# A change to a kernel

A Trainium2 kernel in raw Bass. Each change is traced through the code before it is run; then its result is given, and at the end why.

## The kernel

This version passes the check below. Parts that the changes do not touch are left out, as marked.

~~~python
import concourse.bass as bass
from concourse import mybir
from contextlib import ExitStack
def gat_rgcn_kernel(nc, dst_cols, src_cols, type_cols, dst_units, xT, x, weights, a, bias, b_gate, counts_dram, out):
    f32 = mybir.dt.float32
    f32r = mybir.dt.float32r
    bf16 = mybir.dt.bfloat16
    f16 = mybir.dt.float16
    i32 = mybir.dt.int32
    i16 = mybir.dt.int16
    ALU = mybir.AluOpType
    ACT = mybir.ActivationFunctionType
    X = mybir.AxisListType.X
    ds = bass.ds
    N, D = x.shape
    P = 128
    KT = D // P
    NT = -(-N // P)
    NP = NT * P
    H2 = D // 2
    R = counts_dram.shape[0]
    EPS = 1e-5
    SLOPE = 0.1
    FLT_MAX = 3.4028234e38
    TILES = dst_cols.shape[1]
    BODY = 5
    ALL_TILES = -(-TILES // BODY) * BODY
    STARTS = ALL_TILES - BODY + 1
    LOOP_END = STARTS * (ALL_TILES // BODY)
    SUB = 2
    UNITS = dst_units.shape[0]
    WIN = P // R
    WINDOWS = NP // WIN
    PER = P // WIN
    CODES = NT * R
    SPLIT = NP // 2
    NE = N + N % 2
    NCOL = [(0, 320), (320, NE - 320)]
    PART_S = (NT + 1) // 2
    RING = 4
    RING_A = 3
    STEPS = R + 1
    ITEMS = 1 + 2 * KT
    GB = 3
    SUMS = 2 * KT
    def rows(t):
        return P if t < NT - 1 else N - P * (NT - 1)
    C_dram = nc.dram_tensor("C_dram", (R, NT, P, NP), f32, kind="Internal").ap()
    edges_dram = nc.dram_tensor("edges_dram", (2, NP), f32, kind="Internal").ap()
    ctx = ExitStack()
    with ctx:
        def sem(name):
            return ctx.enter_context(nc.semaphore(name))
        def sb(name, shape, dt, where=ctx):
            return where.enter_context(nc.sbuf_tensor(name, shape, dt))
        M_hi = [sb("M_hi0", [P, KT, NP], f32r)]
        M_lo = [sb("M_lo0", [P, KT, NP], f32r)]
        w_ring = sb("w_raw", [P, RING, H2], f32)
        w_raw = [w_ring[:, b, :] for b in range(RING)]
# ... lines 60 to 71 left out
        h_sum = sb("h_sum", [P, NT, 2], f32)
        h_sq = sb("h_sq", [P, NT], f32)
        h_neg_mean = sb("h_neg_mean", [P, NT], f32)
        y_sum = sb("y_sum", [P, NT], f32)
        y_sq = sb("y_sq", [P, NT], f32)
        neg_mean = sb("neg_mean", [P, NT], f32)
        dots = sb("dots", [P, 4 * NT], f32)
        root_of = dots[:, 0:2]
        root_part = dots[:, 2:4]
        root_bits = dots[:, 4:6].bitcast(i32)
        spare_col = dots[:, 6:8]
        key = sb("key", [P, ALL_TILES], f32)
        table = sb("table", [P, NP], f16)
        ident = ident_r[:, :].bitcast(f32)
        ones = ones_r[:, :].bitcast(f32)
        pick = pick_r[:, :].bitcast(f32)
        with ExitStack() as first:
            xT_raw = sb("xT_raw", [P, KT, N], f32, first)
            iota_i = sb("iota_i", [P, NP], i32, first)
            h_raw = sb("h_raw", [P, NT, H2], f32, first)
        M1 = sb("M1", [P, 2, KT, NP], f32r)
        M_lo.append(M1[:, 0, :, :])
        M_hi.append(M1[:, 1, :, :])
        h_parts = M1[:, :, :, :].rearrange("p s a b -> p s (a b)").rearrange("p s (l t n) -> p (s l) t n", l=2, t=NT)
        def h_part(low, half, t, p=P):
            return h_parts[0:p, 2 * half + low, t, :]
        with ExitStack() as early:
            oh_s = sb("oh_s", [P, ALL_TILES * P], bf16, early)
            Cst = [None, sb("Cst1", [P, NT, R, P], f32r, early)]
            Cst[0] = sb("Cst0", [P, NT, R, P], f32r, early)
            lohi_row = sb("lohi_row", [1, WINDOWS], i32, early)
            zeros = sb("zeros", [P, P], bf16, early)
# ... lines 104 to 110 left out
                part_col = sb("part_col", [P, 1], f32, setup)
                win_edge = sb("win_edge", [P, 2], f32, setup)
# ... lines 113 to 121 left out
            hot = sb("hot", [P, BODY * NP], bf16, early)
# ... lines 123 to 131 left out
                col_sum = sb("col_sum", [P, NP], f32, agg)
                col_parts = sb("col_parts", [P, 2, NP], f32r, agg)
                x1_lo = sb("x1_lo", [P, NT, D], f32r, agg)
            with ExitStack() as elu:
                gt = [sb(f"gt{b}", [P, D], f32, elu) for b in range(2)]
                et = [sb(f"et{b}", [P, D], f32, elu) for b in range(2)]
            xf = sb("xf", [P, NT, D], f32, late)
            last_raw = [sb(f"last_raw{k}", [P, H2], f32, late) for k in range(KT)]
            space2 = sb("space2", [P, NT * D - KT * H2], f32, late)
            u = sb("u", [P, NT, D], f32, late)
            z = sb("z", [P, NT, D], f32, late)
            x1_hi = sb("x1_hi", [P, NT, D], f32r, late)
        hots_in = [hot[:, :], w_ring[:, :, :].rearrange("p b n -> p (b n)").bitcast(bf16)[:, 0:BODY * NP]]
        def one_hot(w, s, c0=0, c=NP):
            return hots_in[w % 2][:, s * NP + c0:s * NP + c0 + c]
        edge_rows = table[0:2, :].bitcast(f32)
        g_parts = [m[:, :, :].rearrange("p a b -> p (a b)") for m in (M_hi[0], M_lo[0])]
        def last_w(low, k):
            return g_parts[low][:, k * H2:(k + 1) * H2]
        ps = ctx.enter_context(nc.psum_tensor("ps", [P, 8 * H2], f32))
        def bank(b, p=P, c0=0, c=H2):
            return ps[0:p, b * H2 + c0:b * H2 + c0 + c]
        def pair(b, p=P):
            return ps[0:p, 2 * b * H2:2 * (b + 1) * H2]
        def xw_bank(t):
            return t if t < NT - 1 else 7
        SUM_BANK = 7
        SUM_COLS = [(0, PART_S * P), (PART_S * P, NP)]
        sum_rows = al_bc[0:2, 0:PART_S * P]
        def turn_bank(j, part):
            return 6 if (j, part) == (NT - 1, 1) else 4
        def turn_blocks(part):
            return (0, PART_S) if part == 0 else (PART_S, NT)
        def hp_pair(t):
            return (0, 1, 2, 3, 2)[t]
        def x1T_pair(t):
            return (1, 0, 1, 3, 2)[t]
# ... lines 169 to 180 left out
        pool_consts = sem("pool_consts")
# ... lines 182 to 192 left out
        window_copied = sem("window_copied")
# ... lines 194 to 254 left out
        SEG_Z = 2
        SEG_U = 4
        SEG_G = SEG_U + 2 * STEPS
        def chunk_rows(n, k):
            block = n // 2 if n < SEG_Z else STEPS + 2 if n < SEG_U else n // 2 - 1
            return block * D + k * P, (n % 2) * H2
        def used_before(n):
            return n * (KT - 1)
        def filled(n):
            return n * NT + NT
        def last_bank(t):
            return 5 + t if t < GB else t - GB
        Q = H2 // 2
        AHEAD = 5
        SPREAD = 8
        DOTS_AHEAD = 7
        WARM = 7
        TILEWISE = [(k, t) for t in range(NT) for k in range(AHEAD, KT)]
        def items(w):
            return TILEWISE[len(TILEWISE) * w // SPREAD:len(TILEWISE) * (w + 1) // SPREAD] if w < SPREAD else []
        def tile_w(t):
            return [w for w in range(SPREAD) if (KT - 1, t) in items(w)][0]
        DRAINS = [(t, piece) for t in range(NT) for piece in range(3)]
        DRAIN_FROM = tile_w(0) + 1
        def drains(w):
            n = 2 * (w - DRAIN_FROM) - 1
            return DRAINS[max(n, 0):max(n + 2, 0)]
        AL_W = DRAIN_FROM + len(DRAINS) // 2 + 1
        E_W, MULT_W = [], []
# ... lines 284 to 286 left out
        def hp_w(j):
            return MULT_W[j] + 3 if j < NT - 2 else WINDOWS
        TWINS = AL_W + 2
        def window_bank(w):
            return 2 if w >= TWINS and (WINDOWS - w) % 2 == 0 else 5
        def last_in_pair(w):
            return max([v for v in range(w) if window_bank(v) == window_bank(w)], default=-1)
        PE_ENGINE, DVE_ENGINE = mybir.EngineType.PE, mybir.EngineType.DVE
        def window_range(engine, w):
            why = "a start and a count of passes over the edge list, worked out above"
            return nc.values_load(lohi_row[0:1, w:w + 1], engines=(engine,), min_val=0, max_val=LOOP_END - 1,
                                  skip_runtime_bounds_check_because=why)
        block = ctx.enter_context(nc.Block())
        @block.sync
        def _(sp):
            def load_chunk(n, k, at=None, first=False):
                if not first:
                    sp.wait_ge(w_lo_done, 8 * n + k - RING + 1)
                r0, c0 = at or chunk_rows(n, k)
                sp.dma_start(w_raw[k % RING][:, :], weights[ds(r0, P), c0:c0 + H2]).then_inc(raw_here[k % RING], 16)
            def load_ahead(n, last=False):
                for k in range(KT):
                    if k < KT - RING:
                        load_chunk(n, k + RING)
                    elif not last:
                        load_chunk(n + 1, k + RING - KT)
            def flush(j):
                sp.wait_ge(window_copied, PER * (j + 1) + 1)
                for m in range(NT):
                    sp.dma_start(C_dram[:, m, :, j * P:(j + 1) * P].rearrange("r p n -> p r n"),
                                 Cst[j % 2][:, m, :, :].bitcast(f32)).then_inc(flushed[j], 16)
            def load_counts(i):
                sp.dma_start(C_hi[:, :, :].bitcast(f32), C_dram[ds(i, 1), :, :, :].rearrange("o m p n -> p (o m) n"))\
                  .then_inc(c_here, 16)
            for k in range(KT):
                load_chunk(0, k, first=k < RING)
                if k > 0:
                    sp.dma_start(xT_raw[:, k, :], xT[k * P:(k + 1) * P, :]).then_inc(xT_here[k], 16)
                if k == RING - 1:
                    sp.dma_start(units_i[:, :], dst_units).then_inc(edges_here, 16)
# ... lines 327 to 338 left out
            for t in range(NT):
                even = P if t < NT - 1 else rows(t) // 16 * 16
                sp.dma_start(u[0:even, t, :], x[t * P:t * P + even, :]).then_inc(x_here[t], 16)
                if even < rows(t):
                    sp.dma_start(u[even:rows(t), t, :], x[t * P + even:N, :]).then_inc(x_here[t], 16)
            sp.wait_ge(window_copied, WINDOWS + 1)
            for k in range(RING):
                load_chunk(SEG_Z, k)
# ... lines 347 to 365 left out
            def step_loads(i, odd, last):
                for h in range(2):
# ... lines 368 to 370 left out
                    if h == 1:
                        sp.wait_ge(edges_read, i + 1)
                        sp.dma_start(edges_dram[1 - odd, :].rearrange("(b n) -> b n", b=2), edge_rows).then_inc(edges_stored, 16)
                    for k in range(RING):
                        load_chunk(n + 1, k, at=((i + 1 + h) * D + k * P, (1 - h) * H2))
# ... lines 376 to 390 left out
            for k in range(KT):
                r0, c0 = chunk_rows(SEG_G + 1, k)
                sp.dma_start(last_raw[k][:, :], weights[ds(r0, P), c0:c0 + H2]).then_inc(last_here[k], 16)
                if k % 2 == 1:
                    load_chunk(SEG_G, RING + k // 2)
            for t in range(NT - 1):
                sp.wait_ge(y2_done, t + 1)
                sp.dma_start(out[t * P:(t + 1) * P, :], u[:, t, :]).then_inc(out_done, 16)
            even = rows(NT - 1) // 16 * 16
            for half in range(2):
                c = slice(half * H2, (half + 1) * H2)
                sp.wait_ge(y2_done, NT + half)
                sp.dma_start(out[P * (NT - 1):P * (NT - 1) + even, c], u[0:even, NT - 1, c]).then_inc(out_done, 16)
            sp.wait_ge(out_done, 16 * (NT + 3))
        @block.gpsimd
        def _(pool):
            pool.iota(iota_i[:, :], pattern=[[1, CODES], [P // 2, WIN]], base=0, channel_multiplier=0).then_inc(pool_consts, 1)
            pool.iota(part_col[:, :], pattern=[[0, 1]], base=0, channel_multiplier=1,
                      allow_small_or_imprecise_dtypes=True).then_inc(pool_consts, 1)
            pool.iota(iota_s[:, :], pattern=[[1, P]], base=0, channel_multiplier=0,
                      allow_small_or_imprecise_dtypes=True).then_inc(pool_consts, 1)
            pool.iota(iota_up[:, :, :], pattern=[[1, SUB], [SUB, UNITS]], base=1, channel_multiplier=0,
                      allow_small_or_imprecise_dtypes=True).then_inc(pool_consts, 1)
            pool.iota(iota_down[:, :, :], pattern=[[-1, SUB], [-SUB, UNITS]], base=1000, channel_multiplier=0,
                      allow_small_or_imprecise_dtypes=True).then_inc(pool_consts, 1)
            pool.iota(iota_body[:, :], pattern=[[BODY, ALL_TILES // BODY]], base=0, channel_multiplier=0,
                      allow_small_or_imprecise_dtypes=True).then_inc(pool_consts, 1)
            def split_chunk(n, k):
                pool.wait_ge(w_hi_done, 8 * n + k + 1)
                pool.tensor_tensor(w_lo[k % RING][:, :], w_raw[k % RING][:, :], w_hi[k % RING][:, :].bitcast(f32),
                                   ALU.subtract).then_inc(w_lo_done, 1)
            def last_chunk(k):
                pool.wait_ge(last_hi_done, k + 1)
                pool.tensor_tensor(last_w(1, k), last_raw[k][:, :], last_w(0, k).bitcast(f32),
                                   ALU.subtract).then_inc(last_lo_done, 1)
            def split_ahead(n, last=False):
                for k in range(KT):
                    if k < KT - RING:
                        split_chunk(n, k + RING)
                    elif not last:
                        split_chunk(n + 1, k + RING - KT)
            pool.wait_ge(window_counted, WINDOWS)
            for k in range(RING):
                split_chunk(SEG_Z, k)
            def x1_low(t):
                pool.wait_ge(x1_hi_done, t + 1)
                pool.tensor_tensor(x1_lo[0:rows(t), t, :], u[0:rows(t), t, :], x1_hi[0:rows(t), t, :].bitcast(f32),
                                   ALU.subtract).then_inc(x1_lo_done, 1)
# ... lines 439 to 455 left out
            split_ahead(SEG_U + 2 * R)
            pool.wait_ge(g_drained, ITEMS + ITEMS * R)
            for k in range(KT):
                split_chunk(SEG_U + 2 * R + 1 + (k + RING) // KT, (k + RING) % KT)
# ... lines 460 to 475 left out
        def _(act):
            act.dma_start(xT_raw[:, 0, :], xT[0:P, :]).then_inc(xT_here[0], 16)
            act.sem_inc(window_copied, 1)
            def split_chunk(n, k, first=False):
                act.wait_ge(raw_here[k % RING], 32 * n + 16 * (k // RING) + 16)
                if not first:
                    m, j = (n, k - RING) if k >= RING else (n - 1, k + KT - RING)
                    if j == KT - 1:
                        act.wait_ge(u_ready, filled(m))
                    else:
                        act.wait_ge(w_used, used_before(m) + j + 1)
                nc.scalar.copy(w_hi[k % RING][:, :], w_raw[k % RING][:, :]).then_inc(w_hi_done, 1)
            def split_ahead(n, last=False):
                for k in range(KT):
                    if k < KT - RING:
                        split_chunk(n, k + RING)
                    elif not last:
                        split_chunk(n + 1, k + RING - KT)
            for k in range(KT):
# ... lines 495 to 498 left out
                act.wait_ge(xT_here[k], 16)
                nc.scalar.copy(M_hi[0][:, k, 0:N], xT_raw[:, k, :]).then_inc(xT_hi_done, 1)
            for k in range(RING - 1):
                split_chunk(1, k)
            def copy_h(half, t):
                act.wait_ge(u_ready, NT * half + t + 1)
                if half == 1 and t > 0:
                    act.wait_ge(dot_done, 2 * t)
                nc.scalar.copy(h_part(0, half, t, rows(t)), bank(xw_bank(t), rows(t))).then_inc(h_hi_done, 1)
                if half == 0:
                    nc.scalar.copy(h_raw[0:rows(t), t, :], bank(xw_bank(t), rows(t))).then_inc(u_drained, 1)
            for t in range(NT):
                copy_h(0, t)
            for k in range(RING - 1, KT):
                split_chunk(1, k)
            def copy_window(w):
                j, v = divmod(w, PER)
                act.wait_ge(window_counted, w + 1)
                if v == 0 and j >= 2:
                    act.wait_ge(flushed[j - 2], 16 * NT)
                    act.wait_ge(turned, 2 * (j - 1))
                nc.scalar.copy(Cst[j % 2][:, :, :, v * WIN:(v + 1) * WIN].rearrange("p m r d -> p (m r) d")
                               .rearrange("p (b q) d -> p b q d", b=2),
                               ps[:, window_bank(w) * H2:(window_bank(w) + 2) * H2]
                               .rearrange("p (b n) -> p b n", b=2)[:, :, 0:SPLIT]
                               .rearrange("p b (q d) -> p b q d", d=WIN)).then_inc(window_copied, 1)
            def copy_summed(j, part):
                m0, m1 = turn_blocks(part)
                act.wait_ge(summed, 2 * j + part + 1)
                act.wait_ge(turned, 2 * j + part)
                nc.scalar.copy(all_r[:, 0:(m1 - m0) * P], bank(turn_bank(j, part), c=(m1 - m0) * P)).then_inc(summed_read, 1)
            def copy_turned(j, part):
                m0, m1 = turn_blocks(part)
                act.wait_ge(turned, 2 * j + part + 1)
                if j >= RING_A:
                    act.wait_ge(att_done, j - RING_A + 1)
                nc.scalar.copy(att16[:, j % RING_A, m0 * P:m1 * P], bank(turn_bank(j, part), c=(m1 - m0) * P)).then_inc(turned_read, 1)
            def add_ar(j):
                act.wait_ge(al_copied, 1)
                if j >= 2:
                    act.wait_ge(attT_lo_done, j - 1)
                nc.scalar.activation(tmp[j % 2][:, :], al_bc[:, :], ACT.Identity, bias=alr[:, NT + j:NT + j + 1])\
                  .then_inc(sum_done, 1)
            def exp_e(j):
                act.wait_ge(leaky_done, j + 1)
                nc.scalar.activation(tmp[j % 2][:, :], tmp[j % 2][:, :], ACT.Exp, scale=-1.0).then_inc(exp_done, 1)
            def att_high(j):
                act.wait_ge(att_done, j + 1)
                nc.scalar.copy(M_hi[0][:, j, :], tmp[j % 2][:, :]).then_inc(attT_hi_done, 1)
            for w in range(WINDOWS):
                copy_window(w)
# ... lines 550 to 558 left out
                if w == AL_W + 2:
                    act.wait_ge(al_ready, 1)
                    nc.scalar.copy(al_bc[:, :].rearrange("p (b n) -> p b n", b=2),
                                   pair(0).rearrange("p (b n) -> p b n", b=2)[:, :, 0:SPLIT]).then_inc(al_copied, 1)
                for j in range(NT):
                    if w == E_W[j]:
# ... lines 565 to 578 left out
            def exp_relu(t):
                act.wait_ge(hp_ready, t + 1)
                if t == 0:
                    act.wait_ge(rowsum_done, 1)
                if t >= 2:
                    act.wait_ge(y_done, t - 1)
                    act.wait_ge(y_sq_done, t - 1)
                s = rowsum[0:rows(t), t:t + 1]
                nc.scalar.activation(et[t % 2][0:rows(t), :], pair(hp_pair(t), rows(t)), ACT.Exp, scale=s).then_inc(elu_exp, 1)
                nc.scalar.activation(gt[t % 2][0:rows(t), :], pair(hp_pair(t), rows(t)), ACT.Relu, scale=s).then_inc(hp_read, 1)
            def square(t):
                r = slice(0, rows(t))
                act.wait_ge(y_done, t + 1)
                nc.scalar.activation(et[t % 2][r, :], u[r, t, :], ACT.Square, bias=neg_mean[r, t:t + 1],
                                     accum_out=y_sq[r, t:t + 1]).then_inc(y_sq_done, 1)
            act.wait_ge(eps_set, 1)
            def std(t0, t1):
                act.wait_ge(y_sq_done, t1)
                nc.scalar.activation(rstd[:, t0:t1], y_sq[:, t0:t1], ACT.Sqrt, bias=eps_col[:, :], scale=1.0 / D).then_inc(std_done, 1)
            def x1T_high(t):
                act.wait_ge(x1T_ready, t + 1)
                nc.scalar.copy(M_hi[0][:, :, t * P:t * P + rows(t)],
                               pair(x1T_pair(t)).rearrange("p (k n) -> p k n", k=KT)[:, :, 0:rows(t)]).then_inc(x1T_hi_done, 1)
# ... lines 602 to 619 left out
            def x1_high(t):
                nc.scalar.copy(x1_hi[0:rows(t), t, :], u[0:rows(t), t, :]).then_inc(x1_hi_done, 1)
            x1_high(0)
            split_chunk(SEG_Z, RING)
# ... lines 624 to 633 left out
            def sums_high(i, odd, half):
                for e in range(half * SUMS // 2, (half + 1) * SUMS // 2):
                    c0, cn = NCOL[e % 2]
                    act.wait_ge(g_ready, ITEMS * i + e + 2)
                    nc.scalar.copy(M_hi[1 - odd][:, e // 2, c0:c0 + cn], bank(5 + (e + 1) % GB, c=cn)).then_inc(sum_hi_done, 1)
            def step_work(i, odd):
                for half in range(2):
                    split_ahead(2 * i + SEG_U + half)
                    sums_high(i, odd, half)
# ... lines 643 to 645 left out
            def last_chunk(k):
                act.wait_ge(last_here[k], 16)
                if k == 0:
                    act.wait_ge(u_ready, filled(SEG_G - 1))
                nc.scalar.copy(last_w(0, k), last_raw[k][:, :]).then_inc(last_hi_done, 1)
            def tanh(t):
                nc.scalar.activation(u[0:rows(t), t, :], u[0:rows(t), t, :], ACT.Tanh).then_inc(tanh_done, 1)
            def turned_u(t, kh):
                act.wait_ge(uT_ready, kh * NT + t + 1)
                nc.scalar.copy(M_hi[1][:, 4 * kh:4 * kh + 4, t * P:t * P + rows(t)],
                               bank(5 + (kh * NT + t) % GB).rearrange("p (k n) -> p k n", k=4)[:, :, 0:rows(t)])\
                  .then_inc(uT_hi_done, 1)
# ... lines 658 to 705 left out
        def _(dve):
            steps = [0]
            def step(ins):
                steps[0] += 1
                ins.then_inc(dve_step, 1)
                dve.wait_ge(dve_step, steps[0])
# ... lines 712 to 714 left out
            dve.sem_inc(edges_back, 16)
            v.memset(ones, 1.0).then_inc(ones_set, 1)
            v.memset(pick[:, 0:3:2], 0.0)
            v.memset(pick[:, 1:2], 1.0)
            v.memset(zeros[:, :], 0.0)
            v.memset(eps_col[:, :], EPS).then_inc(eps_set, 1)
            v.memset(mv[:, :, :], 1.0)
            v.memset(scale[0][:, :], 1.0)
            v.memset(src_h[:, :, :], 0.0)
            v.memset(key[:, :], -1.0)
            v.memset(y_sq[:, :], 1.0)
            step(v.memset(dots[:, :], 0.0))
            dve.wait_ge(pool_consts, 6)
            v.tensor_scalar(table[:, :], iota_i[:, :], 1.0 / (P // 2), None, ALU.mult)
            v.tensor_scalar(ident_r[:, :], iota_s[:, :], part_col[:, :], None, ALU.is_equal)
            v.tensor_scalar(win_edge[:, 0:1], part_col[:, :], float(WIN), None, ALU.mult)
            step(v.tensor_scalar(win_edge[:, 1:2], part_col[:, :], float(WIN), float(WIN - 1), ALU.mult, ALU.add))
            def split_low(n, k):
                dve.wait_ge(w_hi_done, 8 * n + k + 1)
                v.tensor_tensor(w_lo[k % RING][:, :], w_raw[k % RING][:, :], w_hi[k % RING][:, :].bitcast(f32),
                                ALU.subtract).then_inc(w_lo_done, 1)
            def one_hots(c):
                t0, t1 = ALL_TILES * c // KT, ALL_TILES * (c + 1) // KT
                n = t1 - t0
                v.tensor_tensor(oh_s[:, t0 * P:t1 * P].rearrange("p (t a b) -> p t a b", a=P // 2, b=2),
                                iota_s[:, :].rearrange("p (a b) -> p a b", b=2).unsqueeze(1).broadcast_to([P, n, P // 2, 2]),
                                src_h[:, t0:t1, :].unsqueeze(2).broadcast_to([P, n, P // 2, 2]), ALU.is_equal).then_inc(oh_done, 1)
            def lows(k):
                dve.wait_ge(xT_hi_done, k + 1)
                v.tensor_tensor(M_lo[0][:, k, 0:N], xT_raw[:, k, :], M_hi[0][:, k, 0:N].bitcast(f32), ALU.subtract)\
                 .then_inc(xT_lo_done, 1)
                split_low(0, k)
            def unit_limits():
                dve.wait_ge(edges_here, 64)
                tiles_i = units_i[:, :].rearrange("u (s e) -> u s e", s=SUB)
                v.tensor_reduce(unit_mm[:, 0, :], tiles_i, X, ALU.max)
                step(v.tensor_reduce(unit_mm[:, 1, :], tiles_i, X, ALU.min))
                for c in range(2):
                    for h in range(SUB):
                        d = v.tensor_scalar(unit_diag[:, c, h, :], ident[0:UNITS, 0:UNITS], unit_mm[:, c, h:h + 1], None, ALU.mult)
                d.then_inc(units_diag_done, 1)
            def edge_keys():
                v.tensor_scalar(src_in[:, :], ints[:, 1, :], P - 1, None, ALU.bitwise_and)
                step(v.tensor_scalar(src_tile[:, :], ints[:, 1, :], 7, None, ALU.arith_shift_right))
                v.tensor_copy(src_h[:, 0:TILES, :], src_in[:, :].unsqueeze(2).broadcast_to([P, TILES, 2]))
                step(v.scalar_tensor_tensor(code_f[:, :], src_tile[:, :], float(R), ints[:, 2, :], ALU.mult, ALU.add))
                step(v.scalar_tensor_tensor(key[:, 0:TILES], code_f[:, :], 1.0 / (P // 2), ints[:, 0, :], ALU.mult, ALU.add))
# ... lines 762 to 798 left out
            dve.wait_ge(lohi_turned, 1)
            v.tensor_copy(lohi_row[:, :], ps[0:1, 6 * H2:6 * H2 + WINDOWS]).then_inc(row_done, 1)
            dve.wait_ge(row_done, 1)
            def low_h(t):
                r = slice(0, rows(t))
                dve.wait_ge(h_hi_done, t + 1)
                dve.wait_ge(u_drained, NT + t + 1)
                v.tensor_tensor(h_part(1, 0, t, rows(t)), h_raw[r, t, :], h_part(0, 0, t, rows(t)).bitcast(f32),
                                ALU.subtract).then_inc(h_lo_done, 1)
            def dot(half, lr, t, source, junk):
                r = slice(0, rows(t))
                at = (2 * half + lr) * NT + t
                v.scalar_tensor_tensor(junk[r, :], source, 1.0, a_bc[r, half * H2 + lr * D:half * H2 + lr * D + H2],
                                       ALU.mult, ALU.mult, accum_out=dots[r, at:at + 1]).then_inc(dot_done, 1)
            def dot_raw(n):
                t, lr = divmod(n, 2)
                if n > 0:
                    dve.wait_ge(dot_done, n)
                dot(0, lr, t, h_raw[0:rows(t), t, :], h_part(1, 1, NT - 1))
            def drain_h(t, piece):
                r = slice(0, rows(t))
                o = bank(xw_bank(t), rows(t))
                if piece < 2:
                    dve.wait_ge(h_hi_done, NT + t + 1)
                    dve.wait_ge(dot_done, 2 * NT + 2 * t)
                    dot(1, piece, t, o, M_lo[0][:, piece, 0:H2])
                else:
                    v.tensor_tensor(h_part(1, 1, t, rows(t)), o, h_part(0, 1, t, rows(t)).bitcast(f32),
                                    ALU.subtract).then_inc(u_drained, 1)
            def leaky(j):
                dve.wait_ge(sum_done, j + 1)
                v.scalar_tensor_tensor(tmp[j % 2][:, :], tmp[j % 2][:, :], SLOPE, tmp[j % 2][:, :], ALU.mult, ALU.max)\
                 .then_inc(leaky_done, 1)
            def att_mult(j):
                dve.wait_ge(exp_done, j + 1)
                dve.wait_ge(turned_read, 2 * j + 2)
                v.scalar_tensor_tensor(tmp[j % 2][:, :], tmp[j % 2][:, :], FLT_MAX, att16[:, j % RING_A, :], ALU.min, ALU.mult)\
                 .then_inc(att_done, 1)
            def att_low(j):
                dve.wait_ge(attT_hi_done, j + 1)
                v.tensor_tensor(M_lo[0][:, j, :], tmp[j % 2][:, :], M_hi[0][:, j, :].bitcast(f32), ALU.subtract)\
                 .then_inc(attT_lo_done, 1)
            dve.wait_ge(oh_done, KT)
            turns = [dve.alloc_register(f"dve_turn{g}") for g in range(2)]
            for turn in turns:
                dve.reg_mov(turn, 1)
            tile_at = dve.alloc_register("dve_tile_at")
            def hots(w):
                turn = turns[w % 2]
                n = dve.snap(turn, min_val=1, max_val=WINDOWS * ALL_TILES)
                tile = dve.snap(tile_at, min_val=0, max_val=ALL_TILES - BODY)
                for s in range(BODY):
                    dve.wait_ge(counted[w % 2][s], n)
                    v.tensor_scalar(one_hot(w, s), table[:, :], float(WIN * w),
                                    key[:, ds(tile + s, 1)], ALU.add, ALU.is_equal).then_inc(built[w % 2][s], 1)
                dve.reg_add(turn, turn, 1)
                dve.reg_add(tile_at, tile_at, BODY)
            for w in range(WINDOWS):
                first_pass = window_range(DVE_ENGINE, w)
                dve.reg_mod(tile_at, first_pass, STARTS)
                if w == 1:
                    dve.wait_ge(w_lo_done, 2 * KT)
                with dve.Fori(first_pass, LOOP_END, STARTS + BODY):
                    hots(w)
                if w == 0:
                    split_low(1, AHEAD)
# ... lines 865 to 897 left out
            dve.wait_ge(sums_ready, 1)
            v.tensor_scalar(rowsum[:, :], bank(SUM_BANK, c=NT), EPS, None, ALU.add).then_inc(sums_read, 1)
            dve.wait_ge(sums_read, 1)
            v.reciprocal(rowsum[:, :], rowsum[:, :]).then_inc(rowsum_done, 1)
            def add_elu(t):
                r = slice(0, rows(t))
                dve.wait_ge(x_here[t], 16 if t < NT - 1 else 32)
                dve.wait_ge(elu_exp, t + 1)
                dve.wait_ge(hp_read, t + 1)
                step(v.scalar_tensor_tensor(gt[t % 2][r, :], et[t % 2][r, :], 1.0, gt[t % 2][r, :], ALU.min, ALU.add))
                step(v.scalar_tensor_tensor(u[r, t, :], gt[t % 2][r, :], -1.0, u[r, t, :], ALU.add, ALU.add,
                                            accum_out=y_sum[r, t:t + 1]))
                v.tensor_scalar(neg_mean[r, t:t + 1], y_sum[r, t:t + 1], -1.0 / D, None, ALU.mult).then_inc(y_done, 1)
            def inverse_std(t0, t1):
                guess = rstd[:, t0:t1]
                dve.wait_ge(y_sq_done, t1)
                step(v.tensor_scalar(root_of, y_sq[:, t0:t1], 1.0 / D, EPS, ALU.mult, ALU.add))
                step(v.tensor_scalar(root_bits, root_of.bitcast(i32), 1, None, ALU.arith_shift_right))
                step(v.tensor_scalar(guess.bitcast(i32), root_bits, -1.0, 1597463007.0, ALU.mult, ALU.add))
                for _ in range(3):
                    step(v.tensor_tensor(root_part, root_of, guess, ALU.mult))
                    step(v.scalar_tensor_tensor(root_part, root_part, -0.5, guess, ALU.mult, ALU.mult))
                    step(v.scalar_tensor_tensor(guess, root_part, 1.5, guess, ALU.add, ALU.mult))
            def inverted_std(t0, t1, batch):
                dve.wait_ge(std_done, batch)
                step(v.reciprocal(rstd[:, t0:t1], rstd[:, t0:t1]))
            def normalize(t0, t1):
                for t in range(t0, t1):
                    r = slice(0, rows(t))
                    v.tensor_scalar(u[r, t, :], u[r, t, :], neg_mean[r, t:t + 1], rstd[r, t:t + 1], ALU.add, ALU.mult)\
                     .then_inc(x1_done, 1)
            def x1T_low(t):
                dve.wait_ge(x1T_hi_done, t + 1)
                v.tensor_tensor(M_lo[0][:, :, t * P:t * P + rows(t)],
                                pair(x1T_pair(t)).rearrange("p (k n) -> p k n", k=KT)[:, :, 0:rows(t)],
                                M_hi[0][:, :, t * P:t * P + rows(t)].bitcast(f32), ALU.subtract).then_inc(x1T_lo_done, 1)
# ... lines 934 to 956 left out
            def add_u(i, odd, half, t):
                r = slice(0, rows(t))
                if t == 0 and half == 0:
                    dve.wait_ge(edges_back, 16 * i + 16)
                    v.reciprocal(scale[odd][:, :], scale[odd][:, :]).then_inc(scale_ready, 1)
                    dve.wait_ge(scale_ready, i + 1)
                dve.wait_ge(u_ready, 2 * NT * i + NT * (SEG_U + half) + t + 1)
                v.scalar_tensor_tensor(u[r, t, half * H2:(half + 1) * H2], bank(t, rows(t)), scale[odd][r, t:t + 1],
                                       u[r, t, half * H2:(half + 1) * H2], ALU.mult, ALU.add).then_inc(u_drained, 1)
            def column_sums(i):
                dve.wait_ge(c_here, 16 * i + 16)
                v.tensor_reduce(col_sum[:, :], C_hi[:, :, :].bitcast(f32).rearrange("p m n -> p n m"), X, ALU.add)\
                 .then_inc(col_step, 1)
                dve.wait_ge(col_step, 3 * i + 1)
                v.tensor_copy(col_parts[:, 0, :], col_sum[:, :]).then_inc(col_step, 1)
                dve.wait_ge(col_step, 3 * i + 2)
                v.tensor_tensor(col_parts[:, 1, :], col_sum[:, :], col_parts[:, 0, :].bitcast(f32), ALU.subtract).then_inc(col_step, 1)
            def edge_counts(i):
                dve.wait_ge(g_ready, ITEMS * i + 1)
                v.tensor_scalar(edge_rows, bank(5, 2, c=SPLIT), 1.0, None, ALU.max).then_inc(g_drained, 1)
                dve.wait_ge(g_drained, ITEMS * (i + 1) + 1)
                dve.sem_inc(edges_read, 1)
            def sum_low(i, odd, e):
                c0, cn = NCOL[e % 2]
                dve.wait_ge(sum_hi_done, SUMS * i + e + 1)
                v.tensor_tensor(M_lo[1 - odd][:, e // 2, c0:c0 + cn], bank(5 + (e + 1) % GB, c=cn),
                                M_hi[1 - odd][:, e // 2, c0:c0 + cn].bitcast(f32), ALU.subtract).then_inc(g_drained, 1)
            def step_work(i, odd):
                for half in range(2):
                    if half == 0:
                        column_sums(i)
                    add_u(i, odd, half, 0)
                    if half == 0:
                        edge_counts(i)
                    for n in range(SUMS // 2):
                        sum_low(i, odd, half * SUMS // 2 + n)
                        if n < NT - 1:
                            add_u(i, odd, half, n + 1)
# ... lines 995 to 1007 left out
            def minus_x(t):
                r = slice(0, rows(t))
                dve.wait_ge(tanh_done, t + 1)
                dve.wait_ge(xf_done, t + 1)
                step(v.tensor_tensor(u[r, t, :], u[r, t, :], xf[r, t, :], ALU.subtract))
            def gated(o, r, t, c):
                step(v.tensor_tensor(o, o, z[r, t, c], ALU.add))
                step(v.tensor_tensor(o, o, u[r, t, c], ALU.mult))
            def gate(t, half, from_bank):
                r, c = slice(0, rows(t)), slice(half * H2, (half + 1) * H2)
                dve.wait_ge(u_ready, NT * (SEG_G + half) + t + 1)
                o = bank(from_bank, rows(t))
                gated(o, r, t, c)
                v.scalar_tensor_tensor(u[r, t, c], xf[r, t, c], 2.0, o, ALU.mult, ALU.add,
                                       accum_out=h_sum[r, t, half:half + 1]).then_inc(u_drained, 1)
                dve.wait_ge(u_drained, NT * (SEG_G + half) + t + 1 + NT)
            quarters = stats[:, 0:2, :, :].rearrange("p a b s -> p (a b) s")
            def gate_quarter(q, from_bank, from_col):
                t = NT - 1
                r, c = slice(0, rows(t)), slice(q * Q, (q + 1) * Q)
                at = NT * SEG_G + NT if q < 2 else NT * SEG_G + 2 * NT + q - 2
                dve.wait_ge(u_ready, at)
                o = bank(from_bank, rows(t), c0=from_col, c=Q)
                if q < 3:
# ... lines 1032 to 1037 left out
            def normalized(t, mean, op):
                r = slice(0, rows(t))
                dve.wait_ge(std2_done, t + 1)
                step(v.reciprocal(rstd[r, t:t + 1], rstd[r, t:t + 1]))
                v.tensor_scalar(u[r, t, :], u[r, t, :], mean, rstd[r, t:t + 1], op, ALU.mult).then_inc(y2_done, 1)
# ... lines 1043 to 1074 left out
        def _(pe):
            mm = nc.tensor.matmul
            for g in range(2):
                for s in range(BODY):
                    pe.sem_inc(counted[g][s], 1)
            def product_item(k, t, lhs_hi, lhs_lo, opens, closes_, to=None):
                c = slice(t * P, t * P + rows(t))
                o = bank(t if to is None else to, rows(t))
                mm(o, lhs_hi[:, k, c], w_hi[k % RING][:, :], start=opens, stop=False)
                mm(o, lhs_lo[:, k, c], w_hi[k % RING][:, :], start=False, stop=False)
                last = mm(o, lhs_hi[:, k, c], w_lo[k % RING][:, :], start=False, stop=closes_)
                if closes_:
                    last.then_inc(u_ready, 1)
                elif t == NT - 1:
                    last.then_inc(w_used, 1)
            def xw_item(half, k, t):
                if t == 0:
                    pe.wait_ge(w_lo_done, 8 * half + k + 1)
                    if half == 0:
                        pe.wait_ge(xT_lo_done, k + 1)
                if k == 0:
                    pe.wait_ge(u_drained, NT * half + t + 1)
                product_item(k, t, M_hi[0], M_lo[0], k == 0, k == KT - 1, to=xw_bank(t))
            def chunk_items(*ks):
                for k in ks:
                    for t in range(NT):
                        xw_item(0, k, t)
# ... lines 1102 to 1128 left out
                          unit_diag[:, c, :, :].rearrange("u s v -> u (s v)"), start=True, stop=True)
            last.then_inc(units_bcast, 1)
            chunk_items(4, 5, 6)
            pe.wait_ge(lohi_done, 1)
            mm(ps[0:1, 6 * H2:6 * H2 + WINDOWS], lohi[:, 7:8], ident[0:WINDOWS, 0:WINDOWS],
               start=True, stop=True).then_inc(lohi_turned, 1)
            chunk_items(7)
            for k in range(AHEAD):
                for t in range(NT):
                    xw_item(1, k, t)
            def sum_counts(j, part):
                m0, m1 = turn_blocks(part)
                pe.wait_ge(window_copied, PER * (j + 1) + 1)
                if turn_bank(j, part) == 4:
                    pe.wait_ge(turned_read, 2 * j + part)
                o = bank(turn_bank(j, part), c=(m1 - m0) * P).rearrange("p (m n) -> p m n", n=P)
                for r in range(R):
                    last = mm(o, ident_r[:, :], Cst[j % 2][:, m0:m1, r, :], start=r == 0, stop=r == R - 1)
                last.then_inc(summed, 1)
            def turn_sums(j, part):
                m0, m1 = turn_blocks(part)
                pe.wait_ge(summed_read, 2 * j + part + 1)
                for m in range(m1 - m0):
                    last = mm(bank(turn_bank(j, part), c0=m * P, c=P), all_r[:, m * P:(m + 1) * P], ident_r[:, :], start=True, stop=True)
                last.then_inc(turned, 1)
            def att_h(t, d, half):
                c, k = slice(t * P, t * P + rows(t)), slice(0, rows(d))
                o = bank(2 * hp_pair(t) + half, rows(t))
                mm(o, M_hi[0][k, d, c], h_parts[k, 2 * half, d, :], start=d == 0, stop=False)
                mm(o, M_lo[0][k, d, c], h_parts[k, 2 * half, d, :], start=False, stop=False)
                return mm(o, M_hi[0][k, d, c], h_parts[k, 2 * half + 1, d, :], start=False, stop=d == NT - 1)
            def row_sums(d):
                k = slice(0, rows(d))
                for m, att in enumerate((M_hi[0], M_lo[0])):
                    for b, (c0, c1) in enumerate(SUM_COLS):
                        last = mm(bank(SUM_BANK, 2, c=c1 - c0), pick_r[k, 1 - b:3 - b], att[k, d, c0:c1],
                                  start=d == 0 and m == 0 and b == 0, stop=d == NT - 1, skip_group_check=True)
                if d == NT - 1:
                    last.then_inc(sum_rows_ready, 1)
            def turn_row_sums():
                pe.wait_ge(sum_rows_read, 1)
                for t in range(NT):
                    b = 0 if t < PART_S else 1
                    c0 = t * P - SUM_COLS[b][0]
                    last = mm(bank(SUM_BANK, c0=t, c=1), sum_rows[:, c0:c0 + P], ident[0:2, b:b + 1], start=True, stop=True)
                last.then_inc(sums_ready, 1)
            pe.wait_ge(row_done, 1)
            pe.wait_ge(oh_done, KT)
            turns = [pe.alloc_register(f"pe_turn{g}") for g in range(2)]
            for turn in turns:
                pe.reg_mov(turn, 1)
            edge_at = pe.alloc_register("pe_edge_at")
            def counts(w):
                turn = turns[w % 2]
                n = pe.snap(turn, min_val=1, max_val=WINDOWS * ALL_TILES)
                edge = pe.snap(edge_at, min_val=0, max_val=(ALL_TILES - BODY) * P)
                for s in range(BODY):
                    pe.wait_ge(built[w % 2][s], n)
                    for c in range(2):
                        last = mm(bank(window_bank(w) + c, c=SPLIT), oh_s[:, ds(edge + s * P, P)],
                                  one_hot(w, s, c * SPLIT, SPLIT),
                                  start=False, stop=False, skip_group_check=True)
                    last.then_inc(counted[w % 2][s], 1)
                pe.reg_add(turn, turn, 1)
                pe.reg_add(edge_at, edge_at, BODY * P)
            for w in range(WINDOWS):
                first_pass = window_range(PE_ENGINE, w)
                pe.reg_mod(edge_at, first_pass, STARTS)
                pe.reg_mul(edge_at, edge_at, P)
                pe.wait_ge(window_copied, last_in_pair(w) + 2)
                if w == TWINS + (WINDOWS - TWINS) % 2:
                    pe.wait_ge(u_drained, 2 * NT + 4)
                for c in range(2):
# ... lines 1202 to 1228 left out
            def turn_x1(t):
                pe.wait_ge(x1_done, t + 1)
                for k in range(KT):
                    last = nc.tensor.transpose(pair(x1T_pair(t))[:, k * P:k * P + rows(t)], u[0:rows(t), t, k * P:(k + 1) * P],
                                               ident[0:rows(t), 0:rows(t)])
                last.then_inc(x1T_ready, 1)
            E = NT - 1
            pe.wait_ge(window_copied, WINDOWS)
            for half in range(2):
                att_h(1, 0, half)
# ... lines 1239 to 1255 left out
            for t in range(NT):
# ... lines 1257 to 1271 left out
                if t == 3:
                    pe.wait_ge(hp_read, 2)
                    turn_x1(0)
                    turn_x1(1)
            def product(n, lhs_hi, lhs_lo, before, open_=True, close=True, sums_before=None):
                for k in range(KT):
                    pe.wait_ge(w_lo_done, 8 * n + k + 1)
                    if sums_before is not None:
                        pe.wait_ge(g_drained, sums_before + 1 + 2 * (k + 1))
                    for t in range(NT):
                        if k == 0 and open_ and before is not None:
                            pe.wait_ge(u_drained, before + t + 1)
                        product_item(k, t, lhs_hi, lhs_lo, open_ and k == 0, close and k == KT - 1)
            def z_items(k, tiles):
                pe.wait_ge(w_lo_done, 8 * SEG_Z + k + 1)
                for t in tiles:
                    product_item(k, t, M_hi[0], M_lo[0], k == 0, k == KT - 1)
# ... lines 1289 to 1332 left out
            def step_work(i, odd):
                for half in range(2):
                    n = 2 * i + SEG_U + half
                    product(n, M_hi[odd], M_lo[odd], 2 * NT * i + NT * (SEG_U + half),
                            sums_before=ITEMS * i if half == 0 else None)
                    aggregate(i, half)
# ... lines 1339 to 1341 left out
            def turn_u(t, kh):
                it = kh * NT + t
                pe.wait_ge(u_drained, NT * (SEG_G - 2 + kh) + t + 1 + NT)
                if it >= GB:
                    pe.wait_ge(uT_lo_done, it - GB + 1)
                for k in range(4):
                    last = nc.tensor.transpose(bank(5 + it % GB, c0=k * P, c=rows(t)),
                                               u[0:rows(t), t, (4 * kh + k) * P:(4 * kh + k + 1) * P],
                                               ident[0:rows(t), 0:rows(t)])
                last.then_inc(uT_ready, 1)
# ... lines 1352 to 1382 left out
def kernel(**inputs):
# ... lines 1384 to 1393 left out
    def padded(v, fill):
        row = np.full((tiles * 128,), fill, np.int32)
        row[:edges] = v
        return row
# ... lines 1398 to 1413 left out
    args = [nc.dram_tensor(name, v.shape, mybir.dt.from_np(v.dtype), kind="ExternalInput").ap() for name, v in arrays.items()]
    counts = nc.dram_tensor("counts_dram", (relations, -(-n // 128), 128, 128 * -(-n // 128)), mybir.dt.int16, kind="Internal").ap()
    out = nc.dram_tensor("out", (n, d), mybir.dt.float32, kind="ExternalOutput").ap()
# ... lines 1417 to 1419 left out
~~~

## The check

Each version is built for the chip and then run in the instruction-level simulator with its race detector on. The run must end, and the outputs must be finite and agree with the reference within bounds. A version can fail by a data race, a semaphore race, a deadlock, NaN or inf, wrong values, a read of memory that it has not written, or a refusal by the build. The simulator fills memory that was never written with NaN and refuses most reads of bytes that still belong to an earlier tile.

## Change 1, to the kernel above

~~~diff
--- before.py
+++ after.py
@@ -30,10 +30,13 @@
     SUB = 2
     UNITS = dst_units.shape[0]
     WIN = P // R
-    WINDOWS = NP // WIN
+    WINDOWS = N // WIN
+    WIDE = WINDOWS - 2
     PER = P // WIN
     CODES = NT * R
     SPLIT = NP // 2
+    HOT = NP + CODES
+    assert N == WINDOWS * WIN + 1 and WIDE % 2 == 1
     NE = N + N % 2
     NCOL = [(0, 320), (320, NE - 320)]
     PART_S = (NT + 1) // 2
@@ -43,6 +46,10 @@
     ITEMS = 1 + 2 * KT
     GB = 3
     SUMS = 2 * KT
+    def win_at(w):
+        return WIN * w + (w > WIDE)
+    def cols(w):
+        return HOT if w == WIDE else NP
     def rows(t):
         return P if t < NT - 1 else N - P * (NT - 1)
     C_dram = nc.dram_tensor("C_dram", (R, NT, P, NP), f32, kind="Internal").ap()
@@ -81,13 +88,13 @@
         root_bits = dots[:, 4:6].bitcast(i32)
         spare_col = dots[:, 6:8]
         key = sb("key", [P, ALL_TILES], f32)
-        table = sb("table", [P, NP], f16)
+        table = sb("table", [P, HOT], f16)
         ident = ident_r[:, :].bitcast(f32)
         ones = ones_r[:, :].bitcast(f32)
         pick = pick_r[:, :].bitcast(f32)
         with ExitStack() as first:
             xT_raw = sb("xT_raw", [P, KT, N], f32, first)
-            iota_i = sb("iota_i", [P, NP], i32, first)
+            iota_i = sb("iota_i", [P, HOT], i32, first)
             h_raw = sb("h_raw", [P, NT, H2], f32, first)
         M1 = sb("M1", [P, 2, KT, NP], f32r)
         M_lo.append(M1[:, 0, :, :])
@@ -141,10 +148,11 @@
             u = sb("u", [P, NT, D], f32, late)
             z = sb("z", [P, NT, D], f32, late)
             x1_hi = sb("x1_hi", [P, NT, D], f32r, late)
-        hots_in = [hot[:, :], w_ring[:, :, :].rearrange("p b n -> p (b n)").bitcast(bf16)[:, 0:BODY * NP]]
+        hots_in = [hot[:, :], w_ring[:, :, :].rearrange("p b n -> p (b n)").bitcast(bf16)[:, 0:BODY * HOT]]
         def one_hot(w, s, c0=0, c=NP):
-            return hots_in[w % 2][:, s * NP + c0:s * NP + c0 + c]
-        edge_rows = table[0:2, :].bitcast(f32)
+            at = s * (NP, HOT)[w % 2] + c0
+            return hots_in[w % 2][:, at:at + c]
+        edge_rows = table[0:2, 0:NP].bitcast(f32)
         g_parts = [m[:, :, :].rearrange("p a b -> p (a b)") for m in (M_hi[0], M_lo[0])]
         def last_w(low, k):
             return g_parts[low][:, k * H2:(k + 1) * H2]
@@ -311,7 +319,7 @@
                     elif not last:
                         load_chunk(n + 1, k + RING - KT)
             def flush(j):
-                sp.wait_ge(window_copied, PER * (j + 1) + 1)
+                sp.wait_ge(window_copied, min(PER * (j + 1), WINDOWS) + 1)
                 for m in range(NT):
                     sp.dma_start(C_dram[:, m, :, j * P:(j + 1) * P].rearrange("r p n -> p r n"),
                                  Cst[j % 2][:, m, :, :].bitcast(f32)).then_inc(flushed[j], 16)
@@ -404,7 +412,8 @@
             sp.wait_ge(out_done, 16 * (NT + 3))
         @block.gpsimd
         def _(pool):
-            pool.iota(iota_i[:, :], pattern=[[1, CODES], [P // 2, WIN]], base=0, channel_multiplier=0).then_inc(pool_consts, 1)
+            pool.iota(iota_i[:, 0:NP], pattern=[[1, CODES], [P // 2, WIN]], base=0, channel_multiplier=0).then_inc(pool_consts, 1)
+            pool.iota(iota_i[:, NP:HOT], pattern=[[1, CODES]], base=WIN * (P // 2), channel_multiplier=0).then_inc(pool_consts, 1)
             pool.iota(part_col[:, :], pattern=[[0, 1]], base=0, channel_multiplier=1,
                       allow_small_or_imprecise_dtypes=True).then_inc(pool_consts, 1)
             pool.iota(iota_s[:, :], pattern=[[1, P]], base=0, channel_multiplier=0,
@@ -517,7 +526,11 @@
                 if v == 0 and j >= 2:
                     act.wait_ge(flushed[j - 2], 16 * NT)
                     act.wait_ge(turned, 2 * (j - 1))
-                nc.scalar.copy(Cst[j % 2][:, :, :, v * WIN:(v + 1) * WIN].rearrange("p m r d -> p (m r) d")
+                d0 = win_at(w) - j * P
+                if w == WIDE:
+                    nc.scalar.copy(Cst[j % 2][:, :, :, d0 + WIN].rearrange("p m r -> p (m r)"),
+                                   bank(window_bank(w) + 1, c0=SPLIT, c=CODES))
+                nc.scalar.copy(Cst[j % 2][:, :, :, d0:d0 + WIN].rearrange("p m r d -> p (m r) d")
                                .rearrange("p (b q) d -> p b q d", b=2),
                                ps[:, window_bank(w) * H2:(window_bank(w) + 2) * H2]
                                .rearrange("p (b n) -> p b n", b=2)[:, :, 0:SPLIT]
@@ -724,11 +737,13 @@
             v.memset(key[:, :], -1.0)
             v.memset(y_sq[:, :], 1.0)
             step(v.memset(dots[:, :], 0.0))
-            dve.wait_ge(pool_consts, 6)
+            dve.wait_ge(pool_consts, 7)
             v.tensor_scalar(table[:, :], iota_i[:, :], 1.0 / (P // 2), None, ALU.mult)
             v.tensor_scalar(ident_r[:, :], iota_s[:, :], part_col[:, :], None, ALU.is_equal)
-            v.tensor_scalar(win_edge[:, 0:1], part_col[:, :], float(WIN), None, ALU.mult)
-            step(v.tensor_scalar(win_edge[:, 1:2], part_col[:, :], float(WIN), float(WIN - 1), ALU.mult, ALU.add))
+            v.tensor_scalar(win_edge[:, 0:1], part_col[:, :], float(WIDE), None, ALU.is_gt)
+            step(v.tensor_scalar(win_edge[:, 1:2], part_col[:, :], float(WIDE), float(WIN - 1), ALU.is_ge, ALU.add))
+            for c in range(2):
+                step(v.scalar_tensor_tensor(win_edge[:, c:c + 1], part_col[:, :], float(WIN), win_edge[:, c:c + 1], ALU.mult, ALU.add))
             def split_low(n, k):
                 dve.wait_ge(w_hi_done, 8 * n + k + 1)
                 v.tensor_tensor(w_lo[k % RING][:, :], w_raw[k % RING][:, :], w_hi[k % RING][:, :].bitcast(f32),
@@ -849,7 +864,7 @@
                 tile = dve.snap(tile_at, min_val=0, max_val=ALL_TILES - BODY)
                 for s in range(BODY):
                     dve.wait_ge(counted[w % 2][s], n)
-                    v.tensor_scalar(one_hot(w, s), table[:, :], float(WIN * w),
+                    v.tensor_scalar(one_hot(w, s, c=cols(w)), table[:, 0:cols(w)], float(win_at(w)),
                                     key[:, ds(tile + s, 1)], ALU.add, ALU.is_equal).then_inc(built[w % 2][s], 1)
                 dve.reg_add(turn, turn, 1)
                 dve.reg_add(tile_at, tile_at, BODY)
@@ -1138,7 +1153,7 @@
                     xw_item(1, k, t)
             def sum_counts(j, part):
                 m0, m1 = turn_blocks(part)
-                pe.wait_ge(window_copied, PER * (j + 1) + 1)
+                pe.wait_ge(window_copied, min(PER * (j + 1), WINDOWS) + 1)
                 if turn_bank(j, part) == 4:
                     pe.wait_ge(turned_read, 2 * j + part)
                 o = bank(turn_bank(j, part), c=(m1 - m0) * P).rearrange("p (m n) -> p m n", n=P)
@@ -1185,8 +1200,9 @@
                 for s in range(BODY):
                     pe.wait_ge(built[w % 2][s], n)
                     for c in range(2):
-                        last = mm(bank(window_bank(w) + c, c=SPLIT), oh_s[:, ds(edge + s * P, P)],
-                                  one_hot(w, s, c * SPLIT, SPLIT),
+                        n_c = SPLIT if c == 0 else cols(w) - SPLIT
+                        last = mm(bank(window_bank(w) + c, c=n_c), oh_s[:, ds(edge + s * P, P)],
+                                  one_hot(w, s, c * SPLIT, n_c),
                                   start=False, stop=False, skip_group_check=True)
                     last.then_inc(counted[w % 2][s], 1)
                 pe.reg_add(turn, turn, 1)
~~~

### Trace

1. Hunks in order.
   - `WINDOWS` becomes `N // WIN`. New `WIDE = WINDOWS - 2` and `HOT = NP + CODES`, with an assert on N and on the parity of `WIDE`.
   - `win_at(w)` and `cols(w)` are new.
   - `table` and `iota_i` grow to HOT columns.
   - `hots_in[1]`, the `one_hot` stride and `edge_rows` change.
   - `flush` and `sum_counts` cap their `window_copied` wait with `min`.
   - A second iota fills `iota_i[:, NP:HOT]`, and `pool_consts` is waited to 7.
   - `copy_window` uses `d0` and gains a second copy when `w == WIDE`.
   - `win_edge` is computed in four instructions.
   - `hots` and `counts` use widths from `cols(w)`.

2. Constants. `hp_pair` and the waits on `8 * n + k` give NT = 5, NP = 640, KT = 8, H2 = 512, SPLIT = 320. The old iota pattern fills NP = CODES·WIN, so R divides 128. The scale 1/64 must hold CODES = 5R, so R is at most 8. R = 8 gives WIN = 16, CODES = 40, PER = 8, HOT = 680. The assert then allows WINDOWS of 33, 35, 37 or 39. The value of N comes from `x.shape`, and no printed line gives it. Numbers below use WINDOWS = 37, N = 593, WIDE = 35.

3. Coverage of destinations. Window 34 starts at 544 and ends at 559. Window 35 starts at 560 and takes 17 nodes, to 576. Window 36 has `win_at` = 577 and ends at 592 = N-1. Every node has exactly one window.

4. Does the extra column stay inside its block? For w = 35, j = 4, v = 3, d0 = 560-512 = 48, and the column is 64. For w = 36, d0 = 65 and the slice is 65:81. WINDOWS of 35 or 39 also stay in block 4. WINDOWS = 33 would put WIDE at 31, j = 3, d0 = 112, column 128, outside P. That needs N = 529, which no printed line states, so this remains a residual risk.

5. Is the new table value exact in f16? The extra entries are 16 + code/64 with code below 40. Between 16 and 32 an f16 steps by 1/64, so each is exact. With R = 4 they would be 32 + code/64, where the step is 1/32 and odd codes would round. R = 4 has 20 codes and would need only a scale of 32. The scale `P // 2` fits 40 codes closely, which favours R = 8 without proving it.

6. The iotas. Base `WIN * (P // 2)` = 1024 plus 0..39 fills columns 640..679, directly after the first iota's 0..639. The Pool increments are iota_i twice, part_col, iota_s, iota_up, iota_down and iota_body: 7 in all. `dve.wait_ge(pool_consts, 7)` therefore covers the whole of `iota_i` before `table[:, :]` is built.

7. The window edges. Column 0 is (p > WIDE), then 16p plus it. Column 1 is (p >= WIDE) + 15, then plus 16p. For p = 35 the pair is 560 and 576; for p = 36 it is 577 and 592; for p = 34 it is 544 and 559. Each in-place `scalar_tensor_tensor` reads what an earlier instruction wrote. The step after column 1 follows the column 0 write on the same strict FIFO engine, and the loop steps each result. `window_limits`, which reads them, is left out.

8. The one-hot buffers. WIDE is odd, so the wide window uses `hots_in[1]`. That view holds 4·512·2 = 4096 bf16 elements and needs 5·680 = 3400. Even windows keep stride 640 in `hot`, which has 3200. Odd windows write and read stride 680 alike, since both sides call `one_hot`. The reach grows from 6400 to 6800 bytes, both inside ring slot 3, and `dve.wait_ge(w_lo_done, 2 * KT)` at w = 1 protects all slots. Afterwards `sp.wait_ge(window_copied, WINDOWS + 1)` holds back the next loads.

9. The matmuls. For c = 1, n_c = 680-320 = 360 columns, within the 512 of one bank. `copy_window` reads `bank(.. + 1, c0=320, c=40)`, exactly the columns added. Were those columns cleared? The opening matmul per bank lies partly in the omitted lines after `for c in range(2):`. If it opens with start, the PSUM page of the Trainium skill says the bits of the whole bank are cleared, so the first counting pass overwrites columns 320..359 and later passes add. A width of SPLIT is then enough. At least one pass must run in window 35; with no pass those columns would hold old data. An edge list spread over the nodes makes passes there expected.

10. Bank parity. TWINS: TILEWISE has 15 items, `tile_w(0)` = 1, DRAIN_FROM = 2, AL_W = 10, TWINS = 12. With 37 windows the banks at 2 start at w = 13, up to 35; window 36 takes banks 5 and 6. The added wait is at `TWINS + (37-12) % 2` = 13, matching. `last_in_pair(13)` is -1, so the wait is for 1, met by `act.sem_inc(window_copied, 1)`. For w = 35 it is 33, waiting for 35, which means windows 0..33 are copied.

11. Copies and counts. In window 35 the extra ACT copy has no increment, but the following copy on the same FIFO engine carries `window_copied`. Total increments are 37 plus 1 = 38. `flush(4)` and `sum_counts(4, ..)` wait min(40, 37)+1 = 38, so they are met. For j = 3 the value is 33 as before. The bank 6 use by `turn_bank(4, 1)` comes after window 36 is copied.

12. Columns nobody writes now. Block 4 uses `Cst[0]`, and columns 81..127 retain block 2's counts where zeros used to be. Those bytes were written by windows 16..23, so they are finite. In attention they become partitions 81.. of block 4, and `att_h` and `row_sums` slice `rows(d)` = 81, excluding them. In the relation steps column N = 593 enters through NE = 594, but `product_item` reads only `rows(t)` columns, and `scale[odd][r, ..]` is read for real rows. `column_sums` works column by column, so real columns are untouched. `aggregate` is partly left out, but a stale destination column can alter only its own output column.

13. Ordering of the stale area: block 4's first copy at w = 32 waits `flushed[2]` at 80 and `turned` at 6. The later flush only reads. No race appears.

14. `edge_rows` is `table[0:2, 0:640]` as 320 floats, matching SPLIT, after all `hots` reads. `iota_i` grows 160 bytes and `table` 80. The merged view "p (m r)" of Cst has steps R·P and P, which merge to one dim of 40, equal to the source width.

15. The schedule lists `E_W` and `MULT_W` are filled in omitted lines. A multiplication of a block before the last, placed beyond w = 36, would be missed and would hang, yet no printed line shows that.

16. Weighing: no printed line produces a fault. The riskiest new access is the read of PSUM columns 320..359 in window WIDE, closed by `n_c = SPLIT if c == 0 else cols(w) - SPLIT` writing exactly those columns. The remaining doubts are the unstated N and R and the omitted schedule lists. The forecast is a pass.

Verdict before the run: it passes the check (chance of passing: 77 in 100).

### Result

The version passed the check. It also gave the right result on a Trainium2 chip.

## Why change 1 passed

A near version failed with a data race:

~~~text
RaceCondition: Single-core race (core 0)
WRITE(w_raw) without proper synchronization with prior op READ(w_raw) which is PE instruction #844, but this WRITE is only synchronized with PE instructions through #843.
Prior Instruction I-7581 :  PE Matmult out=[dt.float32@ps_set+1024:[[4096, 128], [1, 320]]] in=[dt.bfloat16@w_raw_set+640:[[4096, 128], [1, 320]], dt.bfloat16@oh_s_set:R[PE_tmp_7579][[20480, 128], [1, 128]]] start_tensor_calc=False stop_tensor_calc=False tile_size=(128, 128) tile_position=(0, 0) 
[cut]
~~~

From that version to this one:

~~~diff
--- before.py
+++ after.py
@@ -37,5 +37,5 @@
     SPLIT = NP // 2
     HOT = NP + CODES
-    assert N == WINDOWS * WIN + 1
+    assert N == WINDOWS * WIN + 1 and WIDE % 2 == 1
     NE = N + N % 2
     NCOL = [(0, 320), (320, NE - 320)]
@@ -151,5 +151,6 @@
         hots_in = [hot[:, :], w_ring[:, :, :].rearrange("p b n -> p (b n)").bitcast(bf16)[:, 0:BODY * HOT]]
         def one_hot(w, s, c0=0, c=NP):
-            return hots_in[w % 2][:, s * cols(w) + c0:s * cols(w) + c0 + c]
+            at = s * (NP, HOT)[w % 2] + c0
+            return hots_in[w % 2][:, at:at + c]
         edge_rows = table[0:2, 0:NP].bitcast(f32)
         g_parts = [m[:, :, :].rearrange("p a b -> p (a b)") for m in (M_hi[0], M_lo[0])]
~~~

The likeliest place to break is the five-slot one-hot buffer that windows of one parity share. DVE fills slot `s` after waiting only on `counted[w % 2][s]`, so slot `s` must not reach bytes that a later slot covers in any such window. `at = s * (NP, HOT)[w % 2] + c0` ensures that: odd windows always step 680, wide enough for `cols(WIDE)`. `WIDE % 2 == 1` keeps the wide window out of `hot`, where a stride of 640 would let 680-column slots overlap and slot 4 end at 3240 of 3200.

The near version used `s * cols(w)`: 640 in ordinary odd windows, 680 in `WIDE`. Slot 0 of `WIDE` then covers elements 0 to 679, while slot 1 of the preceding odd window starts at 640. The message names a PE read at `w_raw_set+640`, 320 wide, into `ps_set+1024`, which is bank 2: the first matmul of slot 1. The write is ordered only through #843, likely slot 0's last matmul, and not #844. The printed part of the message does not name the writing instruction; likely it is DVE's slot 0 write of `WIDE`.

The deciding rule comes from the code: a per-slot semaphore does not protect a later slot's bytes. The overlap is from the code and the missing order from the message.

The trace in hindsight. Step 8 decided it: "Odd windows write and read stride 680 alike" is the fact that keeps the buffer safe. It compared writer with reader inside a window, though, and never set the slot semaphores against slot bounds in successive odd windows, so the race was closed without being asked about. Step 16 named the PSUM columns as riskiest instead.



Step 2 took N and R by inference, step 9 assumed the left-out opening matmul and a pass in `WIDE`, step 12 rested partly on left-out `aggregate`, and step 15 on unprinted schedule lists. The simulator pass settles the out-of-range column of step 4 and the schedule hang of step 15 for the checked shape; the correct chip result agrees.

To carry over. When one user of a slotted buffer becomes wider, check that slot `s` reaches no later slot's byte range for every user sharing its per-slot semaphores, across successive users as well as between writer and reader.
